# Pre-norm ALiBi causal attention followed by top-1 routed experts

A Trainium2 kernel in raw Bass, and a series of changes to it. Each change is traced through the code, then its result is given.

The attention phase walks eight groups of four heads, and each group runs 40 rounds that pair a 512-query chunk with a 128-key block. The sync engine loads split high and low parts of queries and keys, with extra ALiBi and row-maximum rows, into `q_aug` and `k_aug`. The tensor engine computes the scores for the maxima in `max_ps` and the scores for the exponentials in three `score_ps` banks. The scalar engine exponentiates the scores into four `probs` slots, GPSIMD adds pairs of rounds for the denominators, and the vector engine reduces maxima and inverts denominators. Explicit semaphores order the engines and DMA transfers, and two alternating halves of the buffers let one group load while the other computes.

## The kernel

This version passes the check below. Parts that the changes do not touch are left out, as marked.

~~~python
from contextlib import ExitStack
import numpy as np
import concourse.bass as bass
from concourse import mybir
from concourse.alu_op_type import AluOpType as ALU
F32 = mybir.dt.float32
F32R = mybir.dt.float32r
BF16 = mybir.dt.bfloat16
I32 = mybir.dt.int32
ACT = mybir.ActivationFunctionType
AX = mybir.AxisListType
P = 128
B, S, D = 2, 2048, 512
H, DH = 16, 32
E = 8
N = B * S
CH = 512
NCH = N // CH
TPC = CH // P
NT = N // P
KC = D // P
HG = P // DH
G = B * H // HG
GB = H // HG
QT = S // P
QC = S // CH
SLOT_TILES = NT + E - 1
SLOTS = (SLOT_TILES + 1) * P
Y_BUFS = 2
EPS = 1e-5
NEG = -1e30
SCALE = float(np.float32(1.0) / np.sqrt(np.float32(DH)))
SLOPES = [float(np.float32(2.0) ** (np.float32(-8.0) / np.float32(i))) for i in range(1, H + 1)]
ROW_ALIBI = 3 * DH
ROW_MAX = ROW_ALIBI + 2
ROWS = ROW_MAX + 2
ROUNDS = [(c, jb) for c in range(QC) for jb in range(TPC * (c + 1))]
NR = len(ROUNDS)
MAX_UNITS = [(i, kc, hh) for i in range(QT) for kc in range(i // TPC + 1) for hh in range(HG)]
NMU = len(MAX_UNITS)
NSU = NR * HG
S_BANKS, M_BANKS, P_SLOTS = 3, 3, 4
PAIR_OF = {}
for _r, (_c, _jb) in enumerate(ROUNDS):
    if _jb < TPC * _c:
        PAIR_OF[_r] = len(PAIR_OF) // 2
NPAIR = len(PAIR_OF) // 2
PAIR_LAST = {p: r for r, p in PAIR_OF.items()}
LAST_ROUND = [max(r for r, (cc, _) in enumerate(ROUNDS) if cc == c) for c in range(QC)]
UNIT, FOLD, TURN, SPLIT = "unit", "fold", "turn", "split"
OF_CHUNK = [[u for u, (i, _, _) in enumerate(MAX_UNITS) if i // TPC == c] for c in range(QC)]
def spread(events, rounds):
    n = len(rounds)
    return {r: events[len(events) * k // n:len(events) * (k + 1) // n] for k, r in enumerate(rounds)}
def units_of(dg, *chunks):
    return [(dg, UNIT, u) for c in chunks for u in OF_CHUNK[c]]
def plan(parts, chains):
    out = [[] for _ in range(NR)]
    for part in parts:
        for r, events in part.items():
            out[r] += events
    for dg, c, r in chains:
        out[r] = [(dg, FOLD, c), *out[r], (dg, TURN, c)]
        out[r + 1] = [(dg, SPLIT, c), *out[r + 1]]
    return out
AHEAD = 14
RATE = NMU // NR
STREAM = units_of(1, *range(QC))
EARLY = STREAM[:RATE * (NR - AHEAD)]
LATE = [(0, UNIT, u) for _, _, u in STREAM[RATE * (NR - AHEAD):]]
PLAN_MID = plan([spread(LATE, range(0, AHEAD)), spread(EARLY, range(AHEAD, NR))],
                [(0, 3, AHEAD), (1, 0, AHEAD + 4), (1, 1, AHEAD + 12), (1, 2, AHEAD + 24)])
PLAN_LAST = plan([spread(LATE, range(0, AHEAD))], [(0, 3, AHEAD)])
PLAN_BEFORE = [units_of(0, 0) + [(0, FOLD, 0)] + units_of(0, 1)[:8] + [(0, TURN, 0), (0, SPLIT, 0)] + units_of(0, 1)[8:]]
PLAN_FIRST = plan([spread(units_of(0, 2), range(0, 9)), spread(units_of(0, 3), range(9, 21)),
                   spread(units_of(1, 0, 1, 2), range(21, NR - 2)), spread(EARLY[OF_CHUNK[3][0]:], range(NR - 2, NR))],
                  [(0, 1, 0), (0, 2, 9), (0, 3, 21), (1, 0, 24), (1, 1, 30), (1, 2, NR - 2)])
def max_banks(this, before, ahead):
    mine = [e for events in this for e in events if e[1] in (UNIT, TURN)]
    theirs = [e for events in before for e in events if e[1] in (UNIT, TURN)]
    out = {}
    for k, e in enumerate(mine):
        bank = (len(mine) - 1 - k) % M_BANKS
        last = None
        if k >= M_BANKS:
            last = mine[k - M_BANKS]
        elif theirs:
            dg, kind, n = theirs[len(theirs) - 1 - bank]
            last = (dg - ahead, kind, n)
        out[e] = bank, last
    return out
BANKS_BEFORE = max_banks(PLAN_BEFORE, [], 0)
BANKS_FIRST = max_banks(PLAN_FIRST, PLAN_BEFORE, 0)
BANKS_MID = max_banks(PLAN_MID, PLAN_MID, 1)
BANKS_LAST = max_banks(PLAN_LAST, PLAN_MID, 1)
def plan_of(g, last):
    if last:
        return PLAN_LAST, BANKS_LAST
    if isinstance(g, int) and g == 0:
        return PLAN_FIRST, BANKS_FIRST
    return PLAN_MID, BANKS_MID
LEAVE_AT = {(LAST_ROUND[c] + 2) % NR: ((LAST_ROUND[c] + 2) // NR, c) for c in range(QC)}
QUARTERS = 4
INVERT_AT = {(LAST_ROUND[c] + 3 + k) % NR: ((LAST_ROUND[c] + 3 + k) // NR, c, k)
             for c in range(QC) for k in range(QUARTERS)}
Y_BEFORE_PAIR = {min([p for p in range(NPAIR) if PAIR_LAST[p] > (LAST_ROUND[c] + 3 + QUARTERS) % NR] or [NPAIR]):
                 ((LAST_ROUND[c] + 3 + QUARTERS) // NR, c) for c in range(QC)}
class Memory:
    pass
def wait_past(eng, sem, count):
    if not isinstance(count, int) or count > 0:
        eng.wait_ge(sem, count)
def earlier_user(u, ring, per_group):
    if u >= ring:
        return 0, u - ring
    return 1, max(v for v in range(per_group) if v % ring == u % ring)
def prenorm_alibi_attention_plus_top1_experts(nc, x, w_qkv, w_o, w_g, w_e, b_e, out):
# ... lines 118 to 120 left out
    m.q_hi_d = nc.dram_tensor("q_hi_d", [G, P, S], F32).ap()
    m.q_lo_d = nc.dram_tensor("q_lo_d", [G, P, S], F32).ap()
    m.k_hi_d = nc.dram_tensor("k_hi_d", [G, P, S], F32).ap()
    m.k_lo_d = nc.dram_tensor("k_lo_d", [G, P, S], F32).ap()
    m.v_d = nc.dram_tensor("v_d", [N, D], F32).ap()
    m.xn_d = nc.dram_tensor("xn_d", [N, D], F32).ap()
    m.y_d = nc.dram_tensor("y_d", [G, P, S], F32).ap()
    m.slot_x_d = nc.dram_tensor("slot_x_d", [SLOTS, D], F32).ap()
    m.slot_y_d = nc.dram_tensor("slot_y_d", [SLOT_TILES * P, D], F32).ap()
    m.k_rows_d = nc.dram_tensor("k_rows_d", [4, H, S], F32).ap()
    m.q_rows_d = nc.dram_tensor("q_rows_d", [6, HG, S], F32).ap()
    with ExitStack() as held:
        def sb(name, shape, dt):
            return held.enter_context(nc.sbuf_tensor(name, shape, dt))
# ... lines 135 to 145 left out
        with ExitStack() as c:
            with nc.sbuf_tensor("w_nat", [P, 2, E, KC, D], F32) as m.w_nat:
                pass
            m.q_aug = c.enter_context(nc.sbuf_tensor("q_aug", [P, 2, HG, S], F32R))
            m.k_aug = c.enter_context(nc.sbuf_tensor("k_aug", [P, 2, HG, S], F32R))
            attend(nc, m)
            right = lambda n, s, d: held.enter_context(nc.sbuf_tensor(n, s, d, side="right"))
# ... lines 153 to 157 left out
def project_and_route(nc, m):
    NQK = 2 * D // P
    NG = NQK + TPC
    BANKS = 4
    AHEAD = 6
    NV = 12
    EIGHTS = P // H
    KEYS = S // EIGHTS
    ZEROED = 2
    with ExitStack() as c:
        sb = lambda n, s, d: c.enter_context(nc.sbuf_tensor(n, s, d))
        pb = lambda n, s, d: c.enter_context(nc.psum_tensor(n, s, d))
        sem = lambda n: c.enter_context(nc.semaphore(n))
# ... lines 171 to 261 left out
        def chunk_pairs(eng, body):
            body(0, 0, True)
            body(0, 1, True)
            with eng.Fori(1, NCH // 2 - 1) as i:
                body(i, 0, True)
                body(i, 1, True)
            body(NCH // 2 - 1, 0, True)
            body(NCH // 2 - 1, 1, False)
        with nc.Block() as block:
            @block.sync
            def _(sp):
# ... lines 273 to 275 left out
                for a in range(TPC):
                    sp.dma_start(xt[:, 0, a], x_c[0][:, a]).then_inc(x_loaded[0] if a == TPC - 1 else x_first[a], 16)
                for k in range(KC):
                    sp.dma_start(w_f[:, k], m.w_qkv[k * P:(k + 1) * P, :]).then_inc(w_loaded[k], 16)
# ... lines 280 to 307 left out
            def _(pool):
# ... lines 309 to 319 left out
                for h in range(H):
                    here = slice(h * EIGHTS, (h + 1) * EIGHTS)
                    nc.gpsimd.memset(cols_row[0:1, 0, here], SLOPES[h]).then_inc(cols_set, 1)
                    nc.gpsimd.memset(cols_row[0:1, 1, here], float(h * S)).then_inc(cols_set, 1)
                pool.wait_ge(cols_set, 2 * H)
                pool.dma_start(slope_col[:, 0:1], cols_row[0:1, 0, :]).then_inc(cols_loaded, 16)
# ... lines 326 to 336 left out
                nc.gpsimd.iota(key_i[:], [[1, KEYS]], base=0, channel_multiplier=KEYS).then_inc(tables, 1)
                nc.gpsimd.iota(rel_i[:], [[P, QT]], base=-P * (QT - TPC), channel_multiplier=1).then_inc(tables, 1)
                nc.gpsimd.iota(first_i[:], [[CH, QC], [0, TPC]], base=0, channel_multiplier=0).then_inc(tables, 1)
                pool.wait_ge(tables, 3)
# ... lines 341 to 370 left out
                for n in range(0, SLOTS // P, ZEROED):
# ... lines 372 to 374 left out
                    pool.dma_start(slots[:, n:n + k, :], zero_f[:, 0:k * D].rearrange("p (n d) -> p n d", d=D)).then_inc(
                        zeros_stored, 16)
                pool.wait_ge(zeros_stored, 16 * len(range(0, SLOTS // P, ZEROED)))
                pool.wait_ge(rows_stored, 16 * 10)
            @block.vector
            def _(dve):
# ... lines 381 to 416 left out
                def low_parts(ch, half):
                    for k in range(KC):
                        dve.wait_ge(tr_hi_done, ch * KC + k + 1)
                        nc.vector.tensor_tensor(xT_lo[:, half, k], trans_ps[:, k % 2], xT_hi[:, half, k].bitcast(F32),
                                                ALU.subtract).then_inc(tr_lo_done, 1)
                steps = [0]
                def step(ins):
                    steps[0] += 1
                    ins.then_inc(step_done, 1)
                    dve.wait_ge(step_done, steps[0])
                def by_tile(a):
                    return a.unsqueeze(2).to_broadcast([P, NT, E])
# ... lines 429 to 438 left out
                def gates():
                    dve.wait_ge(exp_done, 1)
                    step(v.tensor_reduce(col[:], ex[:], AX.X, ALU.add))
                    step(v.reciprocal(rcp[:], col[:]))
                    step(v.tensor_tensor(probs[:], ex[:], by_tile(rcp[:]), ALU.mult))
                    step(v.tensor_reduce(m.gate[:], probs[:], AX.X, ALU.max))
                def first_of_largest():
                    step(v.tensor_tensor(cand[:], probs[:], by_tile(m.gate[:]), ALU.is_equal))
                    step(v.tensor_tensor(cand[:], cand[:], rank_f[:].unsqueeze(1).to_broadcast([P, NT, E]), ALU.mult))
                    step(v.tensor_reduce(col[:], cand[:], AX.X, ALU.max))
                    step(v.tensor_tensor(hot[:], cand[:], by_tile(col[:]), ALU.is_equal))
                    v.tensor_copy(hot_bf[:], hot[:]).then_inc(hot_ready, 1)
# ... lines 451 to 483 left out
                def route_before(e):
                    if e == 2:
                        shift_logits()
                    elif e == 4:
                        gates()
                    elif e == 5:
                        first_of_largest()
# ... lines 491 to 519 left out
            def _(act):
                def root_of(ch):
                    act.wait_ge(var_done, ch * NV + 7)
                    nc.scalar.activation(root[:], var_eps[:], ACT.Sqrt).then_inc(root_done, 1)
                def high_parts(ch, half):
                    for k in range(KC):
                        act.wait_ge(transposed, ch * KC + k + 1)
                        nc.scalar.activation(xT_hi[:, half, k], trans_ps[:, k % 2], ACT.Copy).then_inc(tr_hi_done, 1)
                def body(i, half, more):
# ... lines 529 to 534 left out
                    for e in range(NQK):
                        if e == AHEAD and more:
                            high_parts(ch + 1, 1 - half)
                        if not more and e == 3:
                            act.wait_ge(shifted, 1)
                            nc.scalar.activation(ex[:], lg[:], ACT.Exp).then_inc(exp_done, 1)
                        act.wait_ge(group_done, ch * NG + e + 1)
                        wait_past(act, hi_stored[e % BANKS], 16 * (ch * (NQK // BANKS) + e // BANKS))
                        nc.scalar.activation(st_hi[:, e % BANKS], group_ps[:, e % BANKS], ACT.Copy,
                                             scale=SCALE if e < NQK // 2 else 1.0).then_inc(copied, 1)
                    for a in range(TPC):
                        act.wait_ge(group_done, ch * NG + NQK + a + 1)
# ... lines 547 to 555 left out
            def _(pe):
# ... lines 557 to 564 left out
                def body(i, half, more):
# ... lines 566 to 573 left out
                    for n in range(NG):
# ... lines 575 to 581 left out
                        if n == NQK and not more:
                            pe.wait_ge(hot_ready, 1)
                            nc.tensor.matmul(rank_ps, tri[:], hot_bf[:], start=True, stop=True)
                            nc.tensor.matmul(total_ps, ones_bf[:], hot_bf[:], start=True, stop=True).then_inc(counted, 1)
                        if n == 0:
                            wait_past(pe, copied, ch * NG)
# ... lines 588 to 604 left out
def attend(nc, m):
    with ExitStack() as c:
        sb = lambda n, s, d: c.enter_context(nc.sbuf_tensor(n, s, d))
        pb = lambda n, s, d: c.enter_context(nc.psum_tensor(n, s, d))
        sem = lambda n: c.enter_context(nc.semaphore(n))
# ... lines 610 to 612 left out
        pair_sum = sb("pair_sum", [P, 2, HG, CH], F32)
        bias = sb("bias", [P, 2, HG * QT], F32)
        part_max = sb("part_max", [P, QT * HG, QC], F32)
        row_max = sb("row_max", [P, HG * TPC], F32)
        neg_max = sb("neg_max", [P, P], F32)
# ... lines 618 to 620 left out
        y_sb, den_sb = acc_sb[:, :, 0], acc_sb[:, :, 1]
        score_ps = pb("score_ps", [P, S_BANKS, CH], F32)
        max_ps = pb("max_ps", [P, M_BANKS, CH], F32)
        acc_ps = pb("acc_ps", [P, 2, CH], F32)
        y_ps, den_ps = acc_ps[:, 0], acc_ps[:, 1]
        aug_loaded = [sem("aug_loaded0"), sem("aug_loaded1")]
        first_loaded = [sem(f"first_loaded{cc}") for cc in range(QC - 1)]
        v_loaded = [sem("v_loaded0"), sem("v_loaded1")]
        max_rows_loaded = [sem("max_rows_loaded0"), sem("max_rows_loaded1")]
        y_stored = [sem("y_stored0"), sem("y_stored1")]
        max_scored, max_taken = sem("max_scored"), sem("max_taken")
        max_blank, folded, neg_done, max_turned, max_hi_done, max_lo_done = (
            sem("max_blank"), sem("folded"), sem("neg_done"), sem("max_turned"), sem("max_hi_done"), sem("max_lo_done"))
        bias_ready, scored, exp_done, pv_done, pair_added, pair_used = (
            sem("bias_ready"), sem("scored"), sem("probs_ready"), sem("pv_done"), sem("pair_added"), sem("pair_used"))
        experts_loaded = sem("experts_loaded")
        accs_left, inverted, y_done = sem("accs_left"), sem("inverted"), sem("y_done")
        xn_loaded, slots_stored = [sem("xn_loaded0"), sem("xn_loaded1")], sem("slots_stored")
        XN_TILES = 4
        AUG = 16 * 8
        MAX_ROWS = 16 * (1 + 2 * HG)
        def groups(eng, step):
            step(0, 0, True, False)
            step(1, 1, False, False)
            with eng.Fori(1, G // 2 - 1) as i:
                step(2 * i, 0, False, False)
                step(2 * i + 1, 1, False, False)
            step(G - 2, 0, False, False)
            step(G - 1, 1, False, True)
        def base(eng, g, per_group):
            if isinstance(g, int):
                return g * per_group
            r = eng.alloc_register(f"base{nc.next_id()}")
            eng.reg_mov(r, g * per_group)
            return eng.snap(r, min_val=2 * per_group, max_val=G * per_group)
        with nc.Block() as block:
            @block.sync
            def _(sp):
                def load_qk(g, half, here, loaded):
                    gb = g % GB
                    for part, (kk, qq) in enumerate(((m.k_hi_d, m.q_hi_d), (m.k_lo_d, m.q_hi_d), (m.k_hi_d, m.q_lo_d))):
                        rows = slice(part * DH, (part + 1) * DH)
                        for aug, d in ((k_aug, kk), (q_aug, qq)):
                            sp.dma_start(aug[rows, half, :, here].bitcast(F32),
                                         d[g].rearrange("(h d) n -> d h n", d=DH)[:, :, here]).then_inc(loaded, 16)
                    sp.dma_start(k_aug[ROW_ALIBI:ROWS, half, :, here].bitcast(F32),
                                 m.k_rows_d.rearrange("r (g h) n -> g r h n", h=HG)[gb][:, :, here]).then_inc(loaded, 16)
                    sp.dma_start(q_aug[ROW_ALIBI:ROWS, half, :, here].bitcast(F32), m.q_rows_d[0:4, :, here]).then_inc(loaded, 16)
                def load(g, half):
                    wait_past(sp, pv_done, (g - 1) * NR)
                    if isinstance(g, int) and g == 1:
                        sp.wait_ge(slots_stored, 16 * NT)
                    if isinstance(g, int) and g == 0:
                        for cc in range(QC - 1):
                            load_qk(g, half, slice(cc * CH, (cc + 1) * CH), first_loaded[cc])
                    else:
                        load_qk(g, half, slice(0, S), aug_loaded[half])
                    gb = g % GB
                    v_bg = m.v_d.rearrange("(b j p) (g e) -> b g p j e", b=B, p=P, e=P)
                    sp.dma_start(v_sb[:, half], v_bg[g // GB, gb]).then_inc(v_loaded[half], 16)
                    if isinstance(g, int) and g == 0:
                        load_qk(g, half, slice(S - CH, S), aug_loaded[half])
                def max_rows(g, cc, half):
                    n, here = g * QC + cc, slice(cc * CH, (cc + 1) * CH)
                    sp.wait_ge(max_lo_done, n + 1)
                    sp.dma_start(q_aug[ROW_ALIBI:ROW_MAX, half, :, here].bitcast(F32), m.q_rows_d[4:6, :, here]).then_inc(
                        max_rows_loaded[cc % 2], 16)
                    for row, part in ((ROW_MAX, max_hi), (ROW_MAX + 1, max_lo)):
                        for hh in range(HG):
                            sp.dma_start(q_aug[row:row + 1, half, hh, here].bitcast(F32),
                                         part[hh * TPC:(hh + 1) * TPC, cc % 2].bitcast(F32)).then_inc(max_rows_loaded[cc % 2], 16)
                def y_out(g, cc):
                    sp.wait_ge(y_done, g * QC + cc + 1)
                    sp.dma_start(m.y_d[g, :, cc * CH:(cc + 1) * CH], y_sb[:, cc % 2]).then_inc(y_stored[cc % 2], 16)
                def step(g, half, first, last):
                    if first:
                        max_rows(g, 1, half)
                    elif not last:
                        load(g + 1, 1 - half)
                    else:
                        sp.wait_ge(pv_done, g * NR)
                        for e in range(E):
                            sp.dma_start(m.w_nat[:, 1 - e // (E // 2), e % (E // 2)], m.w_e[e].rearrange("(k p) n -> p k n", p=P)).then_inc(
                                experts_loaded, 16)
                    if first:
                        y_out(g, 0)
                        max_rows(g, 2, half)
                        load(g + 1, 1 - half)
                        y_out(g, 1)
                        max_rows(g, 3, half)
                        max_rows(g + 1, 0, 1 - half)
                        max_rows(g + 1, 1, 1 - half)
                        y_out(g, 2)
                        max_rows(g + 1, 2, 1 - half)
                        return
                    y_out(g - 1, QC - 1)
                    y_out(g, 0)
                    max_rows(g, 3, half)
                    if not last:
                        max_rows(g + 1, 0, 1 - half)
                    y_out(g, 1)
                    if not last:
                        max_rows(g + 1, 1, 1 - half)
                    y_out(g, 2)
                    if last:
                        y_out(g, 3)
                    else:
                        max_rows(g + 1, 2, 1 - half)
# ... lines 729 to 735 left out
            def _(pool):
                def bias_of(g, half):
                    wait_past(pool, exp_done, (g - 1) * NSU)
                    nc.gpsimd.tensor_copy(bias[:, half], m.alibi_bias[:, bass.ts(g % GB, HG * QT)]).then_inc(bias_ready, 1)
                bias_of(0, 0)
                xn_t = m.xn_d.rearrange("(n p) d -> p n d", p=P)
                rows_sb = [buffer[:, 1].bitcast(F32).rearrange("p h (n d) -> p (h n) d", d=D) for buffer in (q_aug, k_aug)]
                def load_rows(k):
                    t0 = k * XN_TILES
                    pool.dma_start(rows_sb[t0 // (NT // 2)][:, t0 % (NT // 2):t0 % (NT // 2) + XN_TILES],
                                   xn_t[:, t0:t0 + XN_TILES]).then_inc(xn_loaded[k % 2], 16)
                pool.wait_ge(aug_loaded[0], AUG)
                pool.wait_ge(max_rows_loaded[0], MAX_ROWS)
                load_rows(0)
                def to_slots(k):
# ... lines 751 to 758 left out
                def normalise(g, cc):
                    n = g * QC + cc
                    pool.wait_ge(inverted, (n + 1) * QUARTERS)
                    nc.gpsimd.tensor_tensor(y_sb[:, cc % 2], y_sb[:, cc % 2], den_sb[:, cc % 2], ALU.mult).then_inc(y_done, 1)
                def step(g, half, first, last):
                    if not last:
                        bias_of(g + 1, 1 - half)
                    exps, used = base(pool, g, NSU), base(pool, g, NPAIR)
                    for p in range(NPAIR + 1):
                        if p in Y_BEFORE_PAIR:
                            back, cc = Y_BEFORE_PAIR[p]
                            if not (first and back):
                                normalise(g - back, cc)
                        if p == NPAIR:
                            break
                        if first:
                            for k in pieces.get(p, []):
                                to_slots(k)
                        r1 = PAIR_LAST[p]
                        s0, s1 = (r1 - 1) % P_SLOTS, r1 % P_SLOTS
                        if not (first and p < 2):
                            pool.wait_ge(pair_used, used + (p - 1))
                        for hh in range(HG):
                            pool.wait_ge(exp_done, exps + (r1 * HG + hh + 1))
                            nc.gpsimd.tensor_tensor(pair_sum[:, p % 2, hh], probs[:, s0, hh], probs[:, s1, hh],
                                                    ALU.add).then_inc(pair_added, 1)
# ... lines 785 to 787 left out
            def _(dve):
                nc.vector.memset(neg_max[:], 0.0).then_inc(max_blank, 1)
                dve.wait_ge(max_blank, 1)
                part = part_max[:].rearrange("p (h i) k -> p h i k", h=HG)
                def take_max(u, bank, units):
                    i, kc, hh = MAX_UNITS[u]
                    w = min(CH, (i + 1) * P - kc * CH)
                    dve.wait_ge(max_scored, units + (u + 1))
                    nc.vector.tensor_reduce(part_max[:, hh * QT + i, kc:kc + 1], max_ps[:, bank, 0:w], AX.X,
                                            ALU.max).then_inc(max_taken, 1)
                def fold(g, cc, units):
# ... lines 799 to 804 left out
                    nc.vector.tensor_tensor(neg_max[:, 0:HG * TPC], m.max_shift[:, bass.ts(n % (GB * QC), HG * TPC)], row_max[:],
                                            ALU.subtract).then_inc(neg_done, 1)
                def low_rows(g, cc, bank):
                    dve.wait_ge(max_hi_done, g * QC + cc + 1)
                    nc.vector.tensor_tensor(max_lo[:, cc % 2], max_ps[0:HG * TPC, bank, 0:P], max_hi[:, cc % 2].bitcast(F32),
                                            ALU.subtract).then_inc(max_lo_done, 1)
                def maxima(events, banks, g, units):
                    for dg, kind, n in events:
                        if kind == UNIT:
                            take_max(n, banks[dg, kind, n][0], units[dg])
                        elif kind == FOLD:
                            fold(g + dg, n, units[dg])
                        elif kind == SPLIT:
                            low_rows(g + dg, n, banks[dg, TURN, n][0])
                def invert(g, cc, k):
                    dve.wait_ge(accs_left, g * QC + cc + 1)
                    quarter = den_sb[:, cc % 2, bass.ts(k, CH // QUARTERS)]
                    nc.vector.reciprocal(quarter, quarter).then_inc(inverted, 1)
                def step(g, half, first, last):
                    events, banks = plan_of(g, last)
                    units = base(dve, g, NMU), None if last else base(dve, g + 1, NMU)
                    for r in range(NR):
                        maxima(events[r], banks, g, units)
                        if r in INVERT_AT:
                            back, cc, k = INVERT_AT[r]
                            if not (first and back):
                                invert(g - back, cc, k)
# ... lines 832 to 836 left out
            def _(act):
                def maxima(events, banks, g):
                    for dg, kind, n in events:
                        if kind == SPLIT:
                            act.wait_ge(max_turned, (g + dg) * QC + n + 1)
                            wait_past(act, max_rows_loaded[n % 2], MAX_ROWS * ((g + dg) * (QC // 2) + n // 2))
                            nc.scalar.activation(max_hi[:, n % 2], max_ps[0:HG * TPC, banks[dg, TURN, n][0], 0:P],
                                                 ACT.Copy).then_inc(max_hi_done, 1)
                def leave(g, cc):
                    act.wait_ge(pv_done, g * NR + LAST_ROUND[cc] + 1)
                    wait_past(act, y_stored[cc % 2], 16 * (g * (QC // 2) + cc // 2))
                    nc.scalar.activation(acc_sb[:, cc % 2], acc_ps[:], ACT.Copy).then_inc(accs_left, 1)
                def step(g, half, first, last):
                    events, banks = plan_of(g, last)
                    act.wait_ge(bias_ready, g + 1)
                    units, rounds, adds = base(act, g, NSU), base(act, g, NR), base(act, g, NPAIR * HG)
                    for r, (cc, jb) in enumerate(ROUNDS):
                        maxima(events[r], banks, g)
                        off = max(0, jb - TPC * cc) * P
                        back, e = earlier_user(r, P_SLOTS, NR)
                        if not (first and back):
                            act.wait_ge(pv_done, rounds + (e + 1 - back * NR))
                            if e in PAIR_OF:
                                act.wait_ge(pair_added, adds + ((PAIR_OF[e] + 1 - back * NPAIR) * HG))
                        dist = jb - TPC * cc + QT - TPC
                        for hh in range(HG):
                            act.wait_ge(scored, units + (r * HG + hh + 1))
                            nc.scalar.activation(probs[:, r % P_SLOTS, hh, off:CH],
                                                 score_ps[:, (r * HG + hh) % S_BANKS, off:CH], ACT.Exp,
                                                 bias=bias[:, half, hh * QT + dist:hh * QT + dist + 1]).then_inc(exp_done, 1)
                        if r in LEAVE_AT:
                            back, done = LEAVE_AT[r]
                            if not (first and back):
                                leave(g - back, done)
                maxima(PLAN_BEFORE[0], BANKS_BEFORE, 0)
                groups(act, step)
                leave(G - 1, QC - 1)
            @block.tensor
            def _(pe):
                def bank_free(event, g, taken):
                    if event:
                        dg, kind, n = event
                        if kind == UNIT:
                            pe.wait_ge(max_taken, taken[dg] + (n + 1))
                        else:
                            pe.wait_ge(max_lo_done, (g + dg) * QC + n + 1)
                def max_unit(half, u, bank):
                    i, kc, hh = MAX_UNITS[u]
                    w = min(CH, (i + 1) * P - kc * CH)
                    diag = kc == i // TPC
                    last = nc.tensor.matmul(max_ps[:, bank, 0:w], q_aug[0:ROW_MAX, half, hh, i * P:(i + 1) * P],
                                            k_aug[0:ROW_MAX, half, hh, kc * CH:kc * CH + w], start=True, stop=not diag)
                    if diag:
                        last = nc.tensor.matmul(max_ps[:, bank, w - P:w], m.ident_bf[:], m.mask_qk[:], start=False, stop=True)
                    last.then_inc(max_scored, 1)
                def maxima(events, banks, g, half, taken):
                    for dg, kind, n in events:
                        if (dg, kind, n) == (1, UNIT, 0):
                            pe.wait_ge(aug_loaded[1 - half], AUG * ((g + 1) // 2 + 1))
                        if isinstance(g, int) and g == 0 and (dg, kind, n) == (0, UNIT, OF_CHUNK[1][0]):
                            pe.wait_ge(first_loaded[1], AUG)
                        if isinstance(g, int) and g == 0 and (dg, kind, n) == (0, UNIT, OF_CHUNK[QC - 1][0]):
                            pe.wait_ge(aug_loaded[0], AUG)
                        bank, earlier = banks[dg, kind, n]
                        bank_free(earlier, g, taken)
                        if kind == UNIT:
                            max_unit((half + dg) % 2, n, bank)
                        else:
                            pe.wait_ge(neg_done, (g + dg) * QC + n + 1)
                            nc.tensor.transpose(max_ps[:, bank, 0:P], neg_max[:], m.ident[:]).then_inc(max_turned, 1)
                def score_unit(half, r, hh, first, exps):
                    cc, jb = ROUNDS[r]
                    off = max(0, jb - TPC * cc) * P
                    diag = jb >= TPC * cc
                    u = r * HG + hh
                    back, e = earlier_user(u, S_BANKS, NSU)
                    if not (first and back):
                        pe.wait_ge(exp_done, exps + (e + 1 - back * NSU))
                    last = nc.tensor.matmul(score_ps[:, u % S_BANKS, off:CH], k_aug[0:ROWS, half, hh, jb * P:(jb + 1) * P],
                                            q_aug[0:ROWS, half, hh, cc * CH + off:(cc + 1) * CH], start=True, stop=not diag)
                    if diag:
                        last = nc.tensor.matmul(score_ps[:, u % S_BANKS, off:off + P], m.ident_bf[:], m.mask_kq[:],
                                                start=False, stop=True)
                    last.then_inc(scored, 1)
                def pair_product(p, start, adds):
                    for hh in range(HG):
                        pe.wait_ge(pair_added, adds + (p * HG + hh + 1))
                        last = nc.tensor.matmul(den_ps[hh * DH:(hh + 1) * DH, :], m.ones[:], pair_sum[:, p % 2, hh],
                                                start=start, stop=False)
                    last.then_inc(pair_used, 1)
                def probs_of(g, r, exps):
                    cc, jb = ROUNDS[r]
                    if jb == 0:
                        wait_past(pe, accs_left, g * QC + cc)
                    pe.wait_ge(exp_done, exps + (r + 1) * HG)
                def has_row_sums(r):
                    return r not in PAIR_OF or r - 2 in PAIR_LAST.values()
                def row_sums(g, r, exps, adds):
                    cc, jb = ROUNDS[r]
                    off = max(0, jb - TPC * cc) * P
                    probs_of(g, r, exps)
                    if r - 2 in PAIR_LAST.values():
                        pair_product(PAIR_OF[r - 2], ROUNDS[r - 2] == (cc, 1), adds)
                    if r not in PAIR_OF:
                        for hh in range(HG):
                            nc.tensor.matmul(den_ps[hh * DH:(hh + 1) * DH, off:CH], m.ones[:],
                                             probs[:, r % P_SLOTS, hh, off:CH], start=jb == 0, stop=r == LAST_ROUND[cc])
                def value_products(g, half, r, exps):
                    cc, jb = ROUNDS[r]
                    off = max(0, jb - TPC * cc) * P
                    if not has_row_sums(r):
                        probs_of(g, r, exps)
                    for hh in range(HG):
                        last = nc.tensor.matmul(y_ps[hh * DH:(hh + 1) * DH, off:CH],
                                                v_sb[:, half, jb, hh * DH:(hh + 1) * DH],
                                                probs[:, r % P_SLOTS, hh, off:CH], start=jb == 0, stop=r == LAST_ROUND[cc])
                    last.then_inc(pv_done, 1)
                def step(g, half, first, last):
                    if first:
                        pe.wait_ge(first_loaded[2], AUG)
                    pe.wait_ge(v_loaded[half], 16 * (g // 2 + 1))
                    exps, adds = base(pe, g, NSU), base(pe, g, NPAIR * HG)
                    taken = base(pe, g, NMU), None if last else base(pe, g + 1, NMU)
                    plan, banks = plan_of(g, last)
                    for r0 in range(0, NR + 2, 2):
                        for r in (r0, r0 + 1) if r0 < NR else ():
                            events = [e for e in plan[r] if e[1] in (UNIT, TURN)]
                            if ROUNDS[r][1] == 0:
                                cc = ROUNDS[r][0]
                                pe.wait_ge(max_rows_loaded[cc % 2], MAX_ROWS * (g * (QC // 2) + cc // 2 + 1))
                            for hh in range(HG):
                                score_unit(half, r, hh, first, exps)
                                maxima(events[len(events) * hh // HG:len(events) * (hh + 1) // HG], banks, g, half, taken)
                        for r in (r0 - 2, r0 - 1) if r0 else ():
                            if has_row_sums(r):
                                row_sums(g, r, exps, adds)
                            value_products(g, half, r, exps)
                pe.wait_ge(first_loaded[0], AUG)
                events = [e for e in PLAN_BEFORE[0] if e[1] in (UNIT, TURN)]
                maxima(events, BANKS_BEFORE, 0, 0, (0, None))
                groups(pe, step)
def run_experts(nc, m):
    with ExitStack() as c:
        sb = lambda n, s, d: c.enter_context(nc.sbuf_tensor(n, s, d))
        pb = lambda n, s, d: c.enter_context(nc.psum_tensor(n, s, d))
        sem = lambda n: c.enter_context(nc.semaphore(n))
        wT_hi, wT_lo = (t[:].rearrange("p a h n -> p (a h n)").rearrange("p (e k d) -> p e k d", e=E, k=KC)
                        for t in (m.q_aug, m.k_aug))
        w_nat = [m.w_nat[:, 1, e] for e in range(E // 2)] + [m.w_nat[:, 0, e] for e in range(E // 2)]
        w_order = [*range(E // 2, E), *range(E // 2)]
# ... lines 987 to 1001 left out
        NW = E * KC
        WO_AT = 1
        def is_tile(j, n):
            return isinstance(j, int) and j == n
        def tile_pairs(eng, body):
            body(0, 0, 0, True)
            body(1, 0, 1, True)
            with eng.Fori(1, SLOT_TILES // 2) as i:
                body(2 * i, i, 0, True)
                body(2 * i + 1, i, 1, True)
            body(SLOT_TILES - 1, SLOT_TILES // 2, 0, False)
# ... lines 1013 to 1020 left out
                def body(j, i, half, more):
                    if more:
                        sp.wait_ge(r_turned, j + 1)
                        sp.dma_start(rows[:, half], x_t[j + 2]).then_inc(rows_loaded[half], 16)
# ... lines 1025 to 1030 left out
                def body(j, i, half, more):
                    pool.wait_ge(y_done, j + 1)
                    pool.dma_start(y_t[j], y_rows[:, half]).then_inc(y_stored[half], 16)
                    if is_tile(j, WO_AT):
                        pool.wait_ge(wo_lo_done, 1)
                        pool.dma_start(m.yT[:, 0], y_chunk(m, 0)).then_inc(y_loaded, 16)
# ... lines 1037 to 1045 left out
                def high_part(j, half):
                    act.wait_ge(r_turned, j + 1)
                    wait_past(act, prod_done, j - 1)
                    nc.scalar.activation(rT_hi[:, half], turn_ps[:, half].rearrange("p (k n) -> p k n", n=P),
                                         ACT.Copy).then_inc(r_hi_done, 1)
                def body(j, i, half, more):
                    if more:
                        high_part(j + 1, 1 - half)
                    if is_tile(j, WO_AT):
                        act.wait_ge(wo_loaded, 16)
                        nc.scalar.activation(m.wo_hi[:], m.yT[:, 0], ACT.Copy).then_inc(wo_hi_done, 1)
# ... lines 1057 to 1067 left out
                def low_part(j, half):
                    dve.wait_ge(r_hi_done, j + 1)
                    nc.vector.tensor_tensor(rT_lo[:, half], turn_ps[:, half].rearrange("p (k n) -> p k n", n=P),
                                            rT_hi[:, half].bitcast(F32), ALU.subtract).then_inc(r_lo_done, 1)
# ... lines 1072 to 1116 left out
def y_chunk(m, ch):
    return m.y_d.rearrange("(b g) p (c n) -> b c p g n", b=B, n=CH)[ch // QC, ch % QC]
def combine(nc, m):
    BUFS = 4
    with ExitStack() as c:
        sb = lambda n, s, d: c.enter_context(nc.sbuf_tensor(n, s, d))
        pb = lambda n, s, d: c.enter_context(nc.psum_tensor(n, s, d))
        sem = lambda n: c.enter_context(nc.semaphore(n))
# ... lines 1125 to 1142 left out
                def load_x(ch):
                    wait_past(sp, added, (ch - BUFS + 1) * TPC)
                    sp.dma_start(x_sb[:, ch % BUFS], x_c[ch]).then_inc(x_loaded[ch % BUFS], 16)
                def load_y(ch):
                    sp.wait_ge(yT_lo_done, ch - Y_BUFS + 1)
                    sp.dma_start(m.yT[:, ch % Y_BUFS], y_chunk(m, ch)).then_inc(yT_loaded[ch % Y_BUFS], 16)
# ... lines 1149 to 1170 left out
            def _(act):
                for ch in range(NCH):
                    if ch >= Y_BUFS:
                        act.wait_ge(yT_loaded[ch % Y_BUFS], 16 * (ch // Y_BUFS))
                    wait_past(act, attn_done, (ch - 1) * TPC)
                    nc.scalar.activation(yT_hi[:, ch % 2], m.yT[:, ch % Y_BUFS], ACT.Copy).then_inc(yT_hi_done, 1)
            @block.vector
            def _(dve):
                def low_part(ch):
                    dve.wait_ge(yT_hi_done, ch + 1)
                    nc.vector.tensor_tensor(yT_lo[:, ch % 2], m.yT[:, ch % Y_BUFS], yT_hi[:, ch % 2].bitcast(F32),
                                            ALU.subtract).then_inc(yT_lo_done, 1)
# ... lines 1183 to 1211 left out
def kernel(**inputs):
# ... lines 1213 to 1217 left out
    for name in names:
        a = np.ascontiguousarray(inputs[name])
        arrays[f"in_{name}"] = a
        args.append(nc.dram_tensor(f"in_{name}", a.shape, mybir.dt.from_np(a.dtype), kind="ExternalInput").ap())
    args.append(nc.dram_tensor("out_rows", (B, S, D), F32, kind="ExternalOutput").ap())
# ... lines 1223 to 1226 left out
~~~

## The check

Each version is built for the chip and then run in the instruction-level simulator with its race detector on. The run must end, and the outputs must be finite and agree with the reference within bounds. A version can fail by a data race (a PSUM bank conflict among them), a semaphore race, a deadlock, NaN or inf, wrong values, a read of memory that it has not written, or a refusal by the build. The simulator fills memory that was never written with NaN and refuses most reads of bytes that still belong to an earlier tile.

## Change 1, to the kernel above

~~~diff
--- before.py
+++ after.py
@@ -34,6 +34,7 @@
 ROW_ALIBI = 3 * DH
 ROW_MAX = ROW_ALIBI + 2
 ROWS = ROW_MAX + 2
+PAD_ROWS = P - ROWS
 ROUNDS = [(c, jb) for c in range(QC) for jb in range(TPC * (c + 1))]
 NR = len(ROUNDS)
 MAX_UNITS = [(i, kc, hh) for i in range(QT) for kc in range(i // TPC + 1) for hh in range(HG)]
@@ -99,12 +100,12 @@
     if isinstance(g, int) and g == 0:
         return PLAN_FIRST, BANKS_FIRST
     return PLAN_MID, BANKS_MID
-LEAVE_AT = {(LAST_ROUND[c] + 2) % NR: ((LAST_ROUND[c] + 2) // NR, c) for c in range(QC)}
+LEAVE_AT = {(LAST_ROUND[c] + 1) % NR: ((LAST_ROUND[c] + 1) // NR, c) for c in range(QC)}
 QUARTERS = 4
-INVERT_AT = {(LAST_ROUND[c] + 3 + k) % NR: ((LAST_ROUND[c] + 3 + k) // NR, c, k)
+INVERT_AT = {(LAST_ROUND[c] + 2 + k) % NR: ((LAST_ROUND[c] + 2 + k) // NR, c, k)
              for c in range(QC) for k in range(QUARTERS)}
-Y_BEFORE_PAIR = {min([p for p in range(NPAIR) if PAIR_LAST[p] > (LAST_ROUND[c] + 3 + QUARTERS) % NR] or [NPAIR]):
-                 ((LAST_ROUND[c] + 3 + QUARTERS) // NR, c) for c in range(QC)}
+Y_BEFORE_PAIR = {min([p for p in range(NPAIR) if PAIR_LAST[p] > (LAST_ROUND[c] + 2 + QUARTERS) % NR] or [NPAIR]):
+                 ((LAST_ROUND[c] + 2 + QUARTERS) // NR, c) for c in range(QC)}
 class Memory:
     pass
 def wait_past(eng, sem, count):
@@ -634,10 +635,12 @@
         bias_ready, scored, exp_done, pv_done, pair_added, pair_used = (
             sem("bias_ready"), sem("scored"), sem("probs_ready"), sem("pv_done"), sem("pair_added"), sem("pair_used"))
         experts_loaded = sem("experts_loaded")
+        pad_zeroed = [sem("pad_zeroed0"), sem("pad_zeroed1")]
         accs_left, inverted, y_done = sem("accs_left"), sem("inverted"), sem("y_done")
         xn_loaded, slots_stored = [sem("xn_loaded0"), sem("xn_loaded1")], sem("slots_stored")
         XN_TILES = 4
         AUG = 16 * 8
+        PADS = 16 * 2
         MAX_ROWS = 16 * (1 + 2 * HG)
         def groups(eng, step):
             step(0, 0, True, False)
@@ -666,12 +669,18 @@
                     sp.dma_start(k_aug[ROW_ALIBI:ROWS, half, :, here].bitcast(F32),
                                  m.k_rows_d.rearrange("r (g h) n -> g r h n", h=HG)[gb][:, :, here]).then_inc(loaded, 16)
                     sp.dma_start(q_aug[ROW_ALIBI:ROWS, half, :, here].bitcast(F32), m.q_rows_d[0:4, :, here]).then_inc(loaded, 16)
+                def zero_pad(half, here, zeroed):
+                    zeros = m.q_rows_d[2][:, here].partition_broadcast(PAD_ROWS)
+                    for aug in (k_aug, q_aug):
+                        sp.dma_start(aug[ROWS:P, half, :, here].bitcast(F32), zeros).then_inc(zeroed, 16)
                 def load(g, half):
                     wait_past(sp, pv_done, (g - 1) * NR)
                     if isinstance(g, int) and g == 1:
                         sp.wait_ge(slots_stored, 16 * NT)
+                        zero_pad(half, slice(0, S), pad_zeroed[half])
                     if isinstance(g, int) and g == 0:
                         for cc in range(QC - 1):
+                            zero_pad(half, slice(cc * CH, (cc + 1) * CH), first_loaded[cc])
                             load_qk(g, half, slice(cc * CH, (cc + 1) * CH), first_loaded[cc])
                     else:
                         load_qk(g, half, slice(0, S), aug_loaded[half])
@@ -679,6 +688,7 @@
                     v_bg = m.v_d.rearrange("(b j p) (g e) -> b g p j e", b=B, p=P, e=P)
                     sp.dma_start(v_sb[:, half], v_bg[g // GB, gb]).then_inc(v_loaded[half], 16)
                     if isinstance(g, int) and g == 0:
+                        zero_pad(half, slice(S - CH, S), pad_zeroed[half])
                         load_qk(g, half, slice(S - CH, S), aug_loaded[half])
                 def max_rows(g, cc, half):
                     n, here = g * QC + cc, slice(cc * CH, (cc + 1) * CH)
@@ -884,8 +894,8 @@
                     i, kc, hh = MAX_UNITS[u]
                     w = min(CH, (i + 1) * P - kc * CH)
                     diag = kc == i // TPC
-                    last = nc.tensor.matmul(max_ps[:, bank, 0:w], q_aug[0:ROW_MAX, half, hh, i * P:(i + 1) * P],
-                                            k_aug[0:ROW_MAX, half, hh, kc * CH:kc * CH + w], start=True, stop=not diag)
+                    last = nc.tensor.matmul(max_ps[:, bank, 0:w], q_aug[:, half, hh, i * P:(i + 1) * P],
+                                            k_aug[:, half, hh, kc * CH:kc * CH + w], start=True, stop=not diag)
                     if diag:
                         last = nc.tensor.matmul(max_ps[:, bank, w - P:w], m.ident_bf[:], m.mask_qk[:], start=False, stop=True)
                     last.then_inc(max_scored, 1)
@@ -893,10 +903,13 @@
                     for dg, kind, n in events:
                         if (dg, kind, n) == (1, UNIT, 0):
                             pe.wait_ge(aug_loaded[1 - half], AUG * ((g + 1) // 2 + 1))
+                            if isinstance(g, int) and g == 0:
+                                pe.wait_ge(pad_zeroed[1], PADS)
                         if isinstance(g, int) and g == 0 and (dg, kind, n) == (0, UNIT, OF_CHUNK[1][0]):
-                            pe.wait_ge(first_loaded[1], AUG)
+                            pe.wait_ge(first_loaded[1], AUG + PADS)
                         if isinstance(g, int) and g == 0 and (dg, kind, n) == (0, UNIT, OF_CHUNK[QC - 1][0]):
                             pe.wait_ge(aug_loaded[0], AUG)
+                            pe.wait_ge(pad_zeroed[0], PADS)
                         bank, earlier = banks[dg, kind, n]
                         bank_free(earlier, g, taken)
                         if kind == UNIT:
~~~

The change zero-fills rows `ROWS` to `P` of `q_aug` and `k_aug`, lets `max_unit` contract over all partitions, and moves `leave` and `invert` one round earlier, while the keys of `Y_BEFORE_PAIR` come out the same. Two things are to be checked: whether every `first_loaded` and `pad_zeroed` wait before `max_unit` covers the `zero_pad` bytes it reads, and whether the `pv_done` count awaited in `leave` is reachable with only the exponentials issued before it.

For chunk 0 of group 0 the sync engine queues two `zero_pad` transfers and eight `load_qk` transfers. All ten raise `first_loaded[0]` by 16, so its full count is 160. The tensor engine's first wait in `attend` is still `pe.wait_ge(first_loaded[0], AUG)`, with `AUG = 16 * 8`, which is 128. The Trainium skill's DMA page says completion is not FIFO per issuing engine, so different sets of eight transfers can supply 128. `max_unit` then reads all partitions with two transfers unproved. The wait on `first_loaded[2]` is short in the same way; `first_loaded[1]` and both `pad_zeroed` counts are awaited in full.

`LEAVE_AT` now puts chunk 0's `leave` after round 4, with 20 exponentials issued and `pv_done` 4 awaited. The products of round 3 follow the scoring of rounds 4 and 5, and unit 23 takes the bank of unit 20, so it needs `exp_done` 21. That is a circle, a second fault. It lies inside `groups(pe, step)`; the short wait stands before that call, so the semaphore race is met first.

Verdict: it fails with a semaphore race.

Result: the version failed with a semaphore race.

~~~text
SemaphoreRace: PE (I-11135) waits for semaphore $154 first_loaded0 >= 128, which can be met by SP (I-2998) (incremented it to 16), SP (I-2999) (incremented it to 32), SP (I-3000) (incremented it to 48), SP (I-3001) (incremented it to 64), SP (I-3002) (incremented it to 80), SP (I-3003) (incremented it to 96), SP (I-3004) (incremented it to 112), SP (I-3005) (incremented it to 128) and also by SP (I-3000) (incremented it to 48), SP (I-3001) (incremented it to 64), SP (I-3002) (incremented it to 80), SP (I-3003) (incremented it to 96), SP (I-3004) (incremented it to 112), SP (I-3005) (incremented it to 128), SP (I-3006) (incremented it to 144), SP (I-3007) (incremented it to 160): on hardware the wait may pass after either.
~~~

## Change 2, to the kernel above

~~~diff
--- before.py
+++ after.py
@@ -99,12 +99,12 @@
     if isinstance(g, int) and g == 0:
         return PLAN_FIRST, BANKS_FIRST
     return PLAN_MID, BANKS_MID
-LEAVE_AT = {(LAST_ROUND[c] + 2) % NR: ((LAST_ROUND[c] + 2) // NR, c) for c in range(QC)}
+LEAVE_AT = {(LAST_ROUND[c] + 1) % NR: ((LAST_ROUND[c] + 1) // NR, c) for c in range(QC)}
 QUARTERS = 4
-INVERT_AT = {(LAST_ROUND[c] + 3 + k) % NR: ((LAST_ROUND[c] + 3 + k) // NR, c, k)
+INVERT_AT = {(LAST_ROUND[c] + 2 + k) % NR: ((LAST_ROUND[c] + 2 + k) // NR, c, k)
              for c in range(QC) for k in range(QUARTERS)}
-Y_BEFORE_PAIR = {min([p for p in range(NPAIR) if PAIR_LAST[p] > (LAST_ROUND[c] + 3 + QUARTERS) % NR] or [NPAIR]):
-                 ((LAST_ROUND[c] + 3 + QUARTERS) // NR, c) for c in range(QC)}
+Y_BEFORE_PAIR = {min([p for p in range(NPAIR) if PAIR_LAST[p] > (LAST_ROUND[c] + 2 + QUARTERS) % NR] or [NPAIR]):
+                 ((LAST_ROUND[c] + 2 + QUARTERS) // NR, c) for c in range(QC)}
 class Memory:
     pass
 def wait_past(eng, sem, count):
@@ -958,19 +958,19 @@
                     exps, adds = base(pe, g, NSU), base(pe, g, NPAIR * HG)
                     taken = base(pe, g, NMU), None if last else base(pe, g + 1, NMU)
                     plan, banks = plan_of(g, last)
-                    for r0 in range(0, NR + 2, 2):
-                        for r in (r0, r0 + 1) if r0 < NR else ():
-                            events = [e for e in plan[r] if e[1] in (UNIT, TURN)]
-                            if ROUNDS[r][1] == 0:
-                                cc = ROUNDS[r][0]
-                                pe.wait_ge(max_rows_loaded[cc % 2], MAX_ROWS * (g * (QC // 2) + cc // 2 + 1))
-                            for hh in range(HG):
+                    for r in range(NR + 1):
+                        events = [e for e in plan[r] if e[1] in (UNIT, TURN)] if r < NR else []
+                        if r < NR and ROUNDS[r][1] == 0:
+                            cc = ROUNDS[r][0]
+                            pe.wait_ge(max_rows_loaded[cc % 2], MAX_ROWS * (g * (QC // 2) + cc // 2 + 1))
+                        for hh in range(HG):
+                            if r < NR:
                                 score_unit(half, r, hh, first, exps)
-                                maxima(events[len(events) * hh // HG:len(events) * (hh + 1) // HG], banks, g, half, taken)
-                        for r in (r0 - 2, r0 - 1) if r0 else ():
-                            if has_row_sums(r):
-                                row_sums(g, r, exps, adds)
-                            value_products(g, half, r, exps)
+                            if r and hh == HG // 2 and has_row_sums(r - 1):
+                                row_sums(g, r - 1, exps, adds)
+                            maxima(events[len(events) * hh // HG:len(events) * (hh + 1) // HG], banks, g, half, taken)
+                        if r:
+                            value_products(g, half, r - 1, exps)
                 pe.wait_ge(first_loaded[0], AUG)
                 events = [e for e in PLAN_BEFORE[0] if e[1] in (UNIT, TURN)]
                 maxima(events, BANKS_BEFORE, 0, 0, (0, None))
~~~

The change makes the tensor engine's products trail scoring by one round, places `row_sums` midway through the next round's scoring, and moves `leave` and `invert` one round earlier, while the keys of `Y_BEFORE_PAIR` come out the same. Two things are to be checked: whether the waits on `pv_done`, `accs_left`, `pair_added` and `pair_used` form no cycle in the new order, and whether `leave` copies each chunk's complete `acc_ps` before the next chunk overwrites it.

Unit `u` takes the bank of unit `u - 3`, so trip r scores with the exponentials of round r - 1 and only the first of round r. `row_sums` for r - 1 needs round r - 1 and a pair that ended at r - 3. GPSIMD's `pair_used` wait concerns pair p - 2, ended at least four rounds before pair p. `value_products` for r - 1 therefore needs one exponential of round r at most. `leave` for chunk 0 stands after all four of round 4 and awaits `pv_done` 4, which trip 4 raises. The tensor engine needs `accs_left` 1 first for the products of round 4, on trip 5, and `invert` needs it from the vector engine's round 5, after that round's maxima. The slot waits of the scalar engine's round r concern round r - 4, whose products are on trip r - 3 and whose pair ends by round r - 3. Each of these waits points backwards.

The last pair products of chunks 1 to 3 fall in `row_sums` of rounds 9, 21 and 37, before last rounds 11, 23 and 39. `row_sums` of a last round precedes its `value_products`, whose final matmul raises `pv_done`. The skill's TensorE page states that matmuls complete in program order, so both halves of `acc_ps` are complete. `wait_past(pe, accs_left, g * QC + cc)` precedes each chunk's first overwrite.

Verdict: it passes the check.

Result: the version passed the check.

## Change 3, on top of change 2

~~~diff
--- before.py
+++ after.py
@@ -34,6 +34,7 @@
 ROW_ALIBI = 3 * DH
 ROW_MAX = ROW_ALIBI + 2
 ROWS = ROW_MAX + 2
+PAD_ROWS = P - ROWS
 ROUNDS = [(c, jb) for c in range(QC) for jb in range(TPC * (c + 1))]
 NR = len(ROUNDS)
 MAX_UNITS = [(i, kc, hh) for i in range(QT) for kc in range(i // TPC + 1) for hh in range(HG)]
@@ -634,10 +635,12 @@
         bias_ready, scored, exp_done, pv_done, pair_added, pair_used = (
             sem("bias_ready"), sem("scored"), sem("probs_ready"), sem("pv_done"), sem("pair_added"), sem("pair_used"))
         experts_loaded = sem("experts_loaded")
+        pad_zeroed = [sem("pad_zeroed0"), sem("pad_zeroed1")]
         accs_left, inverted, y_done = sem("accs_left"), sem("inverted"), sem("y_done")
         xn_loaded, slots_stored = [sem("xn_loaded0"), sem("xn_loaded1")], sem("slots_stored")
         XN_TILES = 4
         AUG = 16 * 8
+        PADS = 16 * 2
         MAX_ROWS = 16 * (1 + 2 * HG)
         def groups(eng, step):
             step(0, 0, True, False)
@@ -666,12 +669,18 @@
                     sp.dma_start(k_aug[ROW_ALIBI:ROWS, half, :, here].bitcast(F32),
                                  m.k_rows_d.rearrange("r (g h) n -> g r h n", h=HG)[gb][:, :, here]).then_inc(loaded, 16)
                     sp.dma_start(q_aug[ROW_ALIBI:ROWS, half, :, here].bitcast(F32), m.q_rows_d[0:4, :, here]).then_inc(loaded, 16)
+                def zero_pad(half, here):
+                    zeros = m.q_rows_d[2][:, here].partition_broadcast(PAD_ROWS)
+                    for aug in (k_aug, q_aug):
+                        sp.dma_start(aug[ROWS:P, half, :, here].bitcast(F32), zeros).then_inc(pad_zeroed[half], 16)
                 def load(g, half):
                     wait_past(sp, pv_done, (g - 1) * NR)
                     if isinstance(g, int) and g == 1:
                         sp.wait_ge(slots_stored, 16 * NT)
+                        zero_pad(half, slice(0, S))
                     if isinstance(g, int) and g == 0:
                         for cc in range(QC - 1):
+                            zero_pad(half, slice(cc * CH, (cc + 1) * CH))
                             load_qk(g, half, slice(cc * CH, (cc + 1) * CH), first_loaded[cc])
                     else:
                         load_qk(g, half, slice(0, S), aug_loaded[half])
@@ -679,6 +688,7 @@
                     v_bg = m.v_d.rearrange("(b j p) (g e) -> b g p j e", b=B, p=P, e=P)
                     sp.dma_start(v_sb[:, half], v_bg[g // GB, gb]).then_inc(v_loaded[half], 16)
                     if isinstance(g, int) and g == 0:
+                        zero_pad(half, slice(S - CH, S))
                         load_qk(g, half, slice(S - CH, S), aug_loaded[half])
                 def max_rows(g, cc, half):
                     n, here = g * QC + cc, slice(cc * CH, (cc + 1) * CH)
@@ -884,8 +894,8 @@
                     i, kc, hh = MAX_UNITS[u]
                     w = min(CH, (i + 1) * P - kc * CH)
                     diag = kc == i // TPC
-                    last = nc.tensor.matmul(max_ps[:, bank, 0:w], q_aug[0:ROW_MAX, half, hh, i * P:(i + 1) * P],
-                                            k_aug[0:ROW_MAX, half, hh, kc * CH:kc * CH + w], start=True, stop=not diag)
+                    last = nc.tensor.matmul(max_ps[:, bank, 0:w], q_aug[:, half, hh, i * P:(i + 1) * P],
+                                            k_aug[:, half, hh, kc * CH:kc * CH + w], start=True, stop=not diag)
                     if diag:
                         last = nc.tensor.matmul(max_ps[:, bank, w - P:w], m.ident_bf[:], m.mask_qk[:], start=False, stop=True)
                     last.then_inc(max_scored, 1)
@@ -893,10 +903,14 @@
                     for dg, kind, n in events:
                         if (dg, kind, n) == (1, UNIT, 0):
                             pe.wait_ge(aug_loaded[1 - half], AUG * ((g + 1) // 2 + 1))
+                            if isinstance(g, int) and g == 0:
+                                pe.wait_ge(pad_zeroed[1], PADS)
                         if isinstance(g, int) and g == 0 and (dg, kind, n) == (0, UNIT, OF_CHUNK[1][0]):
                             pe.wait_ge(first_loaded[1], AUG)
+                            pe.wait_ge(pad_zeroed[0], 2 * PADS)
                         if isinstance(g, int) and g == 0 and (dg, kind, n) == (0, UNIT, OF_CHUNK[QC - 1][0]):
                             pe.wait_ge(aug_loaded[0], AUG)
+                            pe.wait_ge(pad_zeroed[0], QC * PADS)
                         bank, earlier = banks[dg, kind, n]
                         bank_free(earlier, g, taken)
                         if kind == UNIT:
@@ -912,8 +926,8 @@
                     back, e = earlier_user(u, S_BANKS, NSU)
                     if not (first and back):
                         pe.wait_ge(exp_done, exps + (e + 1 - back * NSU))
-                    last = nc.tensor.matmul(score_ps[:, u % S_BANKS, off:CH], k_aug[0:ROWS, half, hh, jb * P:(jb + 1) * P],
-                                            q_aug[0:ROWS, half, hh, cc * CH + off:(cc + 1) * CH], start=True, stop=not diag)
+                    last = nc.tensor.matmul(score_ps[:, u % S_BANKS, off:CH], k_aug[:, half, hh, jb * P:(jb + 1) * P],
+                                            q_aug[:, half, hh, cc * CH + off:(cc + 1) * CH], start=True, stop=not diag)
                     if diag:
                         last = nc.tensor.matmul(score_ps[:, u % S_BANKS, off:off + P], m.ident_bf[:], m.mask_kq[:],
                                                 start=False, stop=True)
@@ -954,6 +968,7 @@
                 def step(g, half, first, last):
                     if first:
                         pe.wait_ge(first_loaded[2], AUG)
+                        pe.wait_ge(pad_zeroed[0], 3 * PADS)
                     pe.wait_ge(v_loaded[half], 16 * (g // 2 + 1))
                     exps, adds = base(pe, g, NSU), base(pe, g, NPAIR * HG)
                     taken = base(pe, g, NMU), None if last else base(pe, g + 1, NMU)
@@ -972,6 +987,7 @@
                         if r:
                             value_products(g, half, r - 1, exps)
                 pe.wait_ge(first_loaded[0], AUG)
+                pe.wait_ge(pad_zeroed[0], PADS)
                 events = [e for e in PLAN_BEFORE[0] if e[1] in (UNIT, TURN)]
                 maxima(events, BANKS_BEFORE, 0, 0, (0, None))
                 groups(pe, step)
~~~

The change zero-fills rows `ROWS` to `P` of `q_aug` and `k_aug`, counts those transfers on `pad_zeroed`, and makes `max_unit` and `score_unit` contract over all partitions. Two things are to be checked: whether rows `ROW_MAX` to `P` add nothing to the products of `max_unit`, and whether each `pad_zeroed[0]` threshold proves that the particular chunks read after it have landed.

`load_qk` fills rows 98 and 99 of `q_aug` from `q_rows_d[2:4]`, and `zero_pad` fills rows 100 to 127 of both buffers from `q_rows_d[2]`. `max_rows` replaces rows 98 and 99 of a chunk only after `sp.wait_ge(max_lo_done, n + 1)`, which follows that chunk's fold, so no later `max_unit` uses those query columns. This place rests on the contents of those DRAM rows and does not decide.

In `load(0, 0)` the sync engine calls `zero_pad` four times, once per chunk. Each call issues two transfers, and all eight add 16 to `pad_zeroed[0]`, for a total of 128. No wait on `pad_zeroed[0]` separates the calls. After its wait on `first_loaded[0]` the tensor engine executes `pe.wait_ge(pad_zeroed[0], PADS)`, a threshold of 32. The Trainium skill's DMA page says that with transfers sharing a semaphore, a later one's completions can fill an earlier one's count. Chunk 1's two transfers can thus supply the 32 meant for chunk 0. Thresholds 64 and 96 have the same defect; only 128 names all eight. The first of these waits is already a semaphore race.

Verdict: it fails with a semaphore race.

Result: the version failed with a semaphore race.

~~~text
SemaphoreRace: PE (I-11136) waits for semaphore $178 pad_zeroed0 >= 32, which can be met by SP (I-2998) (incremented it to 16), SP (I-2999) (incremented it to 32) and also by SP (I-3008) (incremented it to 48), SP (I-3009) (incremented it to 64): on hardware the wait may pass after either.
~~~

## Change 4, on top of change 2

~~~diff
--- before.py
+++ after.py
@@ -34,6 +34,7 @@
 ROW_ALIBI = 3 * DH
 ROW_MAX = ROW_ALIBI + 2
 ROWS = ROW_MAX + 2
+PAD_ROWS = P - ROWS
 ROUNDS = [(c, jb) for c in range(QC) for jb in range(TPC * (c + 1))]
 NR = len(ROUNDS)
 MAX_UNITS = [(i, kc, hh) for i in range(QT) for kc in range(i // TPC + 1) for hh in range(HG)]
@@ -634,10 +635,12 @@
         bias_ready, scored, exp_done, pv_done, pair_added, pair_used = (
             sem("bias_ready"), sem("scored"), sem("probs_ready"), sem("pv_done"), sem("pair_added"), sem("pair_used"))
         experts_loaded = sem("experts_loaded")
+        pad_zeroed = [sem("pad_zeroed0"), sem("pad_zeroed1")]
         accs_left, inverted, y_done = sem("accs_left"), sem("inverted"), sem("y_done")
         xn_loaded, slots_stored = [sem("xn_loaded0"), sem("xn_loaded1")], sem("slots_stored")
         XN_TILES = 4
         AUG = 16 * 8
+        PADS = 16 * 2
         MAX_ROWS = 16 * (1 + 2 * HG)
         def groups(eng, step):
             step(0, 0, True, False)
@@ -666,12 +669,18 @@
                     sp.dma_start(k_aug[ROW_ALIBI:ROWS, half, :, here].bitcast(F32),
                                  m.k_rows_d.rearrange("r (g h) n -> g r h n", h=HG)[gb][:, :, here]).then_inc(loaded, 16)
                     sp.dma_start(q_aug[ROW_ALIBI:ROWS, half, :, here].bitcast(F32), m.q_rows_d[0:4, :, here]).then_inc(loaded, 16)
+                def zero_pad(half, here, zeroed):
+                    zeros = m.q_rows_d[2][:, here].partition_broadcast(PAD_ROWS)
+                    for aug in (k_aug, q_aug):
+                        sp.dma_start(aug[ROWS:P, half, :, here].bitcast(F32), zeros).then_inc(zeroed, 16)
                 def load(g, half):
                     wait_past(sp, pv_done, (g - 1) * NR)
                     if isinstance(g, int) and g == 1:
                         sp.wait_ge(slots_stored, 16 * NT)
+                        zero_pad(half, slice(0, S), pad_zeroed[half])
                     if isinstance(g, int) and g == 0:
                         for cc in range(QC - 1):
+                            zero_pad(half, slice(cc * CH, (cc + 1) * CH), first_loaded[cc])
                             load_qk(g, half, slice(cc * CH, (cc + 1) * CH), first_loaded[cc])
                     else:
                         load_qk(g, half, slice(0, S), aug_loaded[half])
@@ -679,6 +688,7 @@
                     v_bg = m.v_d.rearrange("(b j p) (g e) -> b g p j e", b=B, p=P, e=P)
                     sp.dma_start(v_sb[:, half], v_bg[g // GB, gb]).then_inc(v_loaded[half], 16)
                     if isinstance(g, int) and g == 0:
+                        zero_pad(half, slice(S - CH, S), pad_zeroed[half])
                         load_qk(g, half, slice(S - CH, S), aug_loaded[half])
                 def max_rows(g, cc, half):
                     n, here = g * QC + cc, slice(cc * CH, (cc + 1) * CH)
@@ -862,8 +872,8 @@
                         for hh in range(HG):
                             act.wait_ge(scored, units + (r * HG + hh + 1))
                             nc.scalar.activation(probs[:, r % P_SLOTS, hh, off:CH],
-                                                 score_ps[:, (r * HG + hh) % S_BANKS, off:CH], ACT.Exp,
-                                                 bias=bias[:, half, hh * QT + dist:hh * QT + dist + 1]).then_inc(exp_done, 1)
+                                                 score_ps[:, (r * HG + hh) % S_BANKS, off:CH],
+                                                 ACT.Exp).then_inc(exp_done, 1)
                         if r in LEAVE_AT:
                             back, done = LEAVE_AT[r]
                             if not (first and back):
@@ -912,8 +922,8 @@
                     back, e = earlier_user(u, S_BANKS, NSU)
                     if not (first and back):
                         pe.wait_ge(exp_done, exps + (e + 1 - back * NSU))
-                    last = nc.tensor.matmul(score_ps[:, u % S_BANKS, off:CH], k_aug[0:ROWS, half, hh, jb * P:(jb + 1) * P],
-                                            q_aug[0:ROWS, half, hh, cc * CH + off:(cc + 1) * CH], start=True, stop=not diag)
+                    last = nc.tensor.matmul(score_ps[:, u % S_BANKS, off:CH], k_aug[:, half, hh, jb * P:(jb + 1) * P],
+                                            q_aug[:, half, hh, cc * CH + off:(cc + 1) * CH], start=True, stop=not diag)
                     if diag:
                         last = nc.tensor.matmul(score_ps[:, u % S_BANKS, off:off + P], m.ident_bf[:], m.mask_kq[:],
                                                 start=False, stop=True)
@@ -953,7 +963,7 @@
                     last.then_inc(pv_done, 1)
                 def step(g, half, first, last):
                     if first:
-                        pe.wait_ge(first_loaded[2], AUG)
+                        pe.wait_ge(first_loaded[2], AUG + PADS)
                     pe.wait_ge(v_loaded[half], 16 * (g // 2 + 1))
                     exps, adds = base(pe, g, NSU), base(pe, g, NPAIR * HG)
                     taken = base(pe, g, NMU), None if last else base(pe, g + 1, NMU)
@@ -971,7 +981,7 @@
                             maxima(events[len(events) * hh // HG:len(events) * (hh + 1) // HG], banks, g, half, taken)
                         if r:
                             value_products(g, half, r - 1, exps)
-                pe.wait_ge(first_loaded[0], AUG)
+                pe.wait_ge(first_loaded[0], AUG + PADS)
                 events = [e for e in PLAN_BEFORE[0] if e[1] in (UNIT, TURN)]
                 maxima(events, BANKS_BEFORE, 0, 0, (0, None))
                 groups(pe, step)
~~~

The change zero-fills rows `ROWS` to `P` of `q_aug` and `k_aug`, makes `score_unit` contract over all partitions, and drops the `bias` operand from the `ACT.Exp` activation. Two things are to be checked: whether `score_ps` holds every term of the exponent without `bias`, and whether the tensor engine's waits cover all `zero_pad` transfers, on `first_loaded` and `pad_zeroed`, before `score_unit` reads their rows.

`score_unit` puts keys on partitions, and the old `bias` slice gave each key its value from `m.alibi_bias`. The diff adds to the contraction only rows 100 to 127, filled by `zero_pad` from the row it calls `zeros`, so nothing takes that term's place. A per-key term does not cancel in the row's normalisation, so the weights would be wrong. That fault is in the values.

Chunk 1 of group 0 gets two `zero_pad` and eight `load_qk` transfers, ten increments of 16 on `first_loaded[1]`, 160 in all. The waits on `first_loaded[0]` and `first_loaded[2]` were raised to `AUG + PADS`, but `maxima` keeps `pe.wait_ge(first_loaded[1], AUG)`, which is 128. The Trainium skill's DMA page gives no FIFO completion, so different eights of the ten can satisfy it, leaving `load_qk` rows or pads unproved. `pad_zeroed` is awaited nowhere, so no wait names the count of the pads of chunk 3 and of the other half. The short wait comes first: it precedes chunk 1's first unit in `PLAN_BEFORE`, ahead of `groups(pe, step)` and every `score_unit`. It is a semaphore race.

Verdict: it fails with a semaphore race.

Result: the version failed with a semaphore race.

~~~text
SemaphoreRace: PE (I-11181) waits for semaphore $155 first_loaded1 >= 128, which can be met by SP (I-3008) (incremented it to 16), SP (I-3009) (incremented it to 32), SP (I-3010) (incremented it to 48), SP (I-3011) (incremented it to 64), SP (I-3012) (incremented it to 80), SP (I-3013) (incremented it to 96), SP (I-3014) (incremented it to 112), SP (I-3015) (incremented it to 128) and also by SP (I-3010) (incremented it to 48), SP (I-3011) (incremented it to 64), SP (I-3012) (incremented it to 80), SP (I-3013) (incremented it to 96), SP (I-3014) (incremented it to 112), SP (I-3015) (incremented it to 128), SP (I-3016) (incremented it to 144), SP (I-3017) (incremented it to 160): on hardware the wait may pass after either.
~~~

## Change 5, to the kernel above

~~~diff
--- before.py
+++ after.py
@@ -99,12 +99,12 @@
     if isinstance(g, int) and g == 0:
         return PLAN_FIRST, BANKS_FIRST
     return PLAN_MID, BANKS_MID
-LEAVE_AT = {(LAST_ROUND[c] + 2) % NR: ((LAST_ROUND[c] + 2) // NR, c) for c in range(QC)}
+LEAVE_AT = {(LAST_ROUND[c] + 1) % NR: ((LAST_ROUND[c] + 1) // NR, c) for c in range(QC)}
 QUARTERS = 4
-INVERT_AT = {(LAST_ROUND[c] + 3 + k) % NR: ((LAST_ROUND[c] + 3 + k) // NR, c, k)
+INVERT_AT = {(LAST_ROUND[c] + 2 + k) % NR: ((LAST_ROUND[c] + 2 + k) // NR, c, k)
              for c in range(QC) for k in range(QUARTERS)}
-Y_BEFORE_PAIR = {min([p for p in range(NPAIR) if PAIR_LAST[p] > (LAST_ROUND[c] + 3 + QUARTERS) % NR] or [NPAIR]):
-                 ((LAST_ROUND[c] + 3 + QUARTERS) // NR, c) for c in range(QC)}
+Y_BEFORE_PAIR = {min([p for p in range(NPAIR) if PAIR_LAST[p] > (LAST_ROUND[c] + 2 + QUARTERS) % NR] or [NPAIR]):
+                 ((LAST_ROUND[c] + 2 + QUARTERS) // NR, c) for c in range(QC)}
 class Memory:
     pass
 def wait_past(eng, sem, count):
@@ -858,12 +858,11 @@
                             act.wait_ge(pv_done, rounds + (e + 1 - back * NR))
                             if e in PAIR_OF:
                                 act.wait_ge(pair_added, adds + ((PAIR_OF[e] + 1 - back * NPAIR) * HG))
-                        dist = jb - TPC * cc + QT - TPC
                         for hh in range(HG):
                             act.wait_ge(scored, units + (r * HG + hh + 1))
                             nc.scalar.activation(probs[:, r % P_SLOTS, hh, off:CH],
-                                                 score_ps[:, (r * HG + hh) % S_BANKS, off:CH], ACT.Exp,
-                                                 bias=bias[:, half, hh * QT + dist:hh * QT + dist + 1]).then_inc(exp_done, 1)
+                                                 score_ps[:, (r * HG + hh) % S_BANKS, off:CH],
+                                                 ACT.Exp).then_inc(exp_done, 1)
                         if r in LEAVE_AT:
                             back, done = LEAVE_AT[r]
                             if not (first and back):
~~~

The change moves `leave` and `invert` one round earlier, while the keys of `Y_BEFORE_PAIR` come out the same, and drops the `bias` operand from the `ACT.Exp` activation that fills `probs`. Two things are to be checked: whether the `pv_done` count awaited in `leave` is reachable while the tensor engine scores rounds in pairs through the `score_ps` banks, and whether `score_ps` holds every term of the exponent without `bias`.

`LAST_ROUND[0]` is 3, so `LEAVE_AT` now holds chunk 0 at round 4. The scalar engine issues the four exponentials of round 4, bringing `exp_done` to 20, and then `leave` waits for `pv_done` 4. The tensor engine works in steps of two: with `r0` 4 it scores rounds 4 and 5 and only afterwards runs `value_products` for rounds 2 and 3. Round 5 is units 20 to 23. With `S_BANKS` 3, units 20, 21 and 22 need `exp_done` 18, 19 and 20, which are there. Unit 23 takes the bank of unit 20 and needs 21.

The circle closes. Exponential 21 belongs to round 5, behind `leave`; `leave` needs the products of round 3; those stand behind unit 23; unit 23 needs exponential 21.

`score_unit` is untouched, so `score_ps` holds what it held when `bias`, a per-key value from `m.alibi_bias`, was added to it. Dropping that term is a second fault, in the values, but the run stops in group 0 before any output can be compared.

Verdict: it deadlocks.

Result: the version deadlocked.

~~~text
DeadlockException: Deadlock detected!
simulate(): machine quiescent with 59 timeline(s) still parked — deadlock:
  core 0 I-11407: parked on DeviceAcquire { device: Engine { engine: PE, component: WAIT_STAGE }, role: OTHER, parts: DeviceParts { mask: 65535, mode: 0 } }
  core 0 I-11407: parked on SemWait { wait: SyncWait { sync_type: semaphore, id: 173, ant_name: Some("probs_ready"), wait_mode: sem_ge_imm, wait_value: Some(21), wait_reg: None }, receive_overhead_ns: 29 }
  core 0 I-11409: parked on DeviceAcquire { device: Engine { engine: PE, component: WAIT_STAGE }, role: OTHER, parts: DeviceParts { mask: 65535, mode: 0 } }
  core 0 I-11411: parked on DeviceAcquire { device: Engine { engine: PE, component: WAIT_STAGE }, role: OTHER, parts: DeviceParts { mask: 65535, mode: 0 } }
[cut]
~~~
